# A change to a kernel

A Trainium2 kernel in Tile. Each change is traced through the code before it is run; then its result is given, and at the end why.

## The inputs

The reference program's inputs, by name, type and shape:

~~~text
x: float32 [12500, 128]
src: int32 [212500]
dst: int32 [212500]
edge_weight: float32 [212500]
L0_gnn_W1: float32 [128, 128]
L0_gnn_att_src1: float32 [4, 32]
L0_gnn_att_dst1: float32 [4, 32]
L0_gnn_bias1: float32 [128]
L0_gnn_W2: float32 [128, 128]
L0_gnn_att_src2: float32 [4, 32]
L0_gnn_att_dst2: float32 [4, 32]
L0_gnn_bias2: float32 [128]
L1_gnn_Wm: float32 [257, 128]
L1_gnn_bm: float32 [128]
L1_gnn_W1: float32 [256, 128]
L1_gnn_b1: float32 [128]
L1_gnn_W2: float32 [128, 128]
L1_gnn_b2: float32 [128]
~~~

## The kernel

This version passes the check below. Parts that the changes do not touch are left out, as marked.

~~~python
from contextlib import ExitStack
import numpy as np
import concourse.bass as bass
import concourse.tile as tile
from concourse import mybir
from concourse._compat import with_exitstack
from concourse.bass import ds
F32 = mybir.dt.float32
I32 = mybir.dt.int32
BF = mybir.dt.bfloat16
AF = mybir.ActivationFunctionType
ALU = mybir.AluOpType
PSUM = bass.MemoryType.PSUM
DRAM = bass.MemoryType.DRAM
P = 128
N = 12500
E = 212500
H = 4
C = 32
R = 16
T = 15
S = T * P
Q = 2006
D = Q - 1886
NW = -(-(E + D) // Q)
NT = -(-N // P) + 1
NPAD = NT * P
FRONT = 2 * P
NCH = -(-E // S)
EPAD = -(-(FRONT + NCH * S + S + 2 * R) // P) * P
BIG = 1.0e30
MAGIC = 1.5 * 2.0 ** 23
ROW = P + 2 * H
GROUPS = [1, 2, 2, 3, 3] + [5] * 19
EARLY = 3
TABDVE = list(range(1, 40, 2))
HDVE = [0, 1, 2, 3, 4]
START = 3
CHUNK = 6
HALF = 3
TAB = 8
EDG = 9
FLU = 7
REST = [2, 3, 1]
PEF = {}
FILL = [0, 4, 5, 7, 10, 12]
TURN1 = {-3: [], -2: [], -1: [-1] + [TAB] * 4 + [-1] + [EDG] * 30 + ([TAB] * 4 + [-1]) * 2 + [TAB] * 4,
         0: ([0] + [TAB] * 2) * 3 + ([-1] + [TAB] * 2) * 2 + [0, TAB, TAB, -1, TAB, TAB, 0, TAB, TAB, -1] + [EDG] * 12}
GAT1 = [0, 9, 7, 1, 0, 1, 9, 9, 9, 0, 9, 1, 9, 9, -1, 7, 7, -1, 0, 9, 1, -1, 9, 0, 1, 9, 9, 7, 1, -1, 1, 9]
GAT = [0, 1, 0, 1, 0, 1, -1, -1, 0, 1, -1, 0, 1, 1, -1, 1]
LAST1 = [1, 1, 1, 1, 0, 1, 0, 1, 0, 1, -1, -1, 0, 0, -1, 0, 0, -1, 0, 0, -1, 0, -1, 0, -1, 0] + [-1] * 9
LAST2 = [0, 1, 0, 1, 0, 1, -1, -1, -1, 1, -1, 0, 1, 1, 0, 1, -1, -1, -1, 0, 0, -1, 0, 0, -1, -1, 0, -1, -1,
         0, -1, 0, -1, -1, -1]
SAGE = [1, 0, 1, 0, 0, 1, 0, 0, -1, 0, -1, 0]
@with_exitstack
def body(ctx, tc, xT, xpad, src, dst, ew, W1, W1T, att, bias1, W2, W2T, bias2, Wm, bm, Wu, b1, Wo, b2, out):
    nc = tc.nc
    assert sum(GROUPS) == NW and CHUNK == 2 * HALF and NT % HALF == 0
    cst = ctx.enter_context(tc.tile_pool(name="cst", bufs=1))
    res = ctx.enter_context(tc.tile_pool(name="res", bufs=1))
    gp = ctx.enter_context(tc.tile_pool(name="gp", bufs=4))
    b2p = ctx.enter_context(tc.tile_pool(name="b2p", bufs=2))
    b6p = ctx.enter_context(tc.tile_pool(name="b6p", bufs=6))
    xp = ctx.enter_context(tc.tile_pool(name="xp", bufs=5))
    sp = ctx.enter_context(tc.tile_pool(name="sp", bufs=3))
    dp = ctx.enter_context(tc.tile_pool(name="dp", bufs=1, space=DRAM))
    ps = ctx.enter_context(tc.tile_pool(name="ps", bufs=2, space=PSUM))
    ps1 = ctx.enter_context(tc.tile_pool(name="ps1", bufs=1, space=PSUM))
    tab1 = dp.tile([NPAD, ROW], F32, name="tab1")
    tab2 = dp.tile([NPAD, ROW], F32, name="tab2")
    ytab = dp.tile([NPAD, P], F32, name="ytab")
    zctab = dp.tile([NPAD, 2 * P], F32, name="zctab")
    nc.scalar.preload_act_table_set("natural_log_exp_and_others")
    later = []
    def around(ap, off, n, step=T):
        return bass.AP(tensor=ap.tensor, offset=ap.offset + off, ap=[[step, P], [1, n]])
    def wtile(name, ap, shape, now=False):
        t = cst.tile(shape, F32, name=name)
        if now:
            nc.scalar.dma_start(t, ap)
        else:
            later.append((t, ap))
        return t
    def brow(name, ap):
        return wtile(name, bass.AP(tensor=ap.tensor, offset=ap.offset, ap=[[0, P], [1, P]]), [P, P])
    srcs = res.tile([P, NW, T], I32, name="srcs")
    nc.sync.dma_start(srcs[:, 0, :], around(src, FRONT, T))
    d0 = b2p.tile([P, 1, T + 2], I32, name="d17")
    nc.sync.dma_start(d0[:, 0, :], around(dst, FRONT - 1, T + 2))
    ews = res.tile([P, NW, R], F32, name="ews")
    nc.sync.dma_start(ews[:, 0, :T], around(ew, FRONT, T))
    look = b2p.tile([NW, 2, 2 * P], I32, name="look", tag="rt")
    nc.sync.dma_start(look, bass.AP(tensor=dst.tensor, offset=dst.offset + FRONT - P - D,
                                    ap=[[Q, NW], [Q, 2], [1, 2 * P]]))
    w1t = wtile("w1t", W1T, [P, P], True)
    attc = wtile("attc", att, [P, 4], True)
    w1e = cst.tile([P, ROW], F32, name="w1e")
    nc.scalar.dma_start(w1e[:, :P], W1)
    flags = cst.tile([P, 4 + len(GROUPS)], F32, name="flags")
    nc.vector.memset(flags, 0.0)
    iota1 = cst.tile([P, P], F32, name="iota1")
    nc.gpsimd.iota(iota1, pattern=[[1, P]], base=1, channel_multiplier=0,
                   allow_small_or_imprecise_dtypes=True)
    pcol = cst.tile([P, 1], F32, name="pcol")
    nc.gpsimd.iota(pcol, pattern=[[0, 1]], base=1, channel_multiplier=1,
                   allow_small_or_imprecise_dtypes=True)
    qcol = cst.tile([P, 1], F32, name="qcol")
    nc.gpsimd.iota(qcol, pattern=[[0, 1]], base=-D, channel_multiplier=Q,
                   allow_small_or_imprecise_dtypes=True)
    bmask = cst.tile([P, H], F32, name="bmask")
    nc.vector.memset(bmask, 0.0)
    for h in range(H):
        nc.vector.memset(bmask[h * C:(h + 1) * C, h:h + 1], 1.0)
    place = cst.tile([P, R], F32, name="place")
    nc.gpsimd.iota(place, pattern=[[1, R]], base=1 + T - T // 2, channel_multiplier=R,
                   allow_small_or_imprecise_dtypes=True)
    iotat = cst.tile([P, P], F32, name="iotat")
    nc.gpsimd.iota(iotat, pattern=[[T, P]], base=T, channel_multiplier=0,
                   allow_small_or_imprecise_dtypes=True)
    under = cst.tile([P, R], F32, name="under")
    nc.gpsimd.iota(under, pattern=[[1, R]], base=-(T // 2), channel_multiplier=0,
                   allow_small_or_imprecise_dtypes=True)
    wide = cst.tile([P, P + 2], F32, name="wide")
    nc.gpsimd.iota(wide, pattern=[[1, P + 2]], base=0, channel_multiplier=0,
                   allow_small_or_imprecise_dtypes=True)
    nc.vector.tensor_scalar(wide, wide, pcol, None, op0=ALU.is_equal)
    ident = cst.tile([P, P], F32, name="ident")
    nc.vector.tensor_copy(ident, wide[:, 1:P + 1])
    twice = cst.tile([P, P], F32, name="twice")
    nc.vector.tensor_scalar(twice, ident, 2.0, None, op0=ALU.mult)
    identb = cst.tile([P, P], BF, name="identb")
    nc.vector.tensor_copy(identb, ident)
    ones = cst.tile([P, P], F32, name="ones")
    nc.vector.memset(ones, 1.0)
    eps = cst.tile([P, 1], F32, name="eps")
    nc.vector.memset(eps, 1e-5)
    masks = cst.tile([P, 2], I32, name="masks")
# ... lines 138 to 141 left out
    for i in range(2):
        t = cst.tile([H, P + 1], F32, name=f"csm{i}")
        nc.vector.memset(t[:, 0:1], -BIG)
        csm.append(t)
        t = cst.tile([P, P + 1], F32, name=f"csl{i}")
        nc.vector.memset(t[:, 0:1], -BIG)
        csl.append(t)
    def attention_columns(wt, we, k):
        amat = cst.tile([P, 2, H], F32, name=f"amat{k}")
        for i in range(2):
            nc.vector.tensor_scalar(amat[:, i, :], bmask, attc[:, k + i:k + i + 1], None, op0=ALU.mult)
        pa = ps1.tile([P, 512], F32, name="pa", tag="fin")
        nc.tensor.matmul(pa[:, :2 * H], wt, amat.rearrange("p a h -> p (a h)"), start=True, stop=True)
        nc.vector.tensor_copy(we[:, P:], pa[:, :2 * H])
    attention_columns(w1t, w1e, 0)
    cur = look[:, :, P:P + 1]
    same = b2p.tile([NW, 2, 2, P], F32, name="same", tag="rb")
    nc.vector.tensor_tensor(same.rearrange("w i s p -> w i (s p)"), look, cur.to_broadcast([NW, 2, 2 * P]),
                            op=ALU.is_equal)
    runs = cst.tile([NW, 2, 2], F32, name="runs")
    nc.vector.tensor_reduce(runs, same, axis=mybir.AxisListType.X, op=ALU.add)
    back = cst.tile([NW, 2, 1], F32, name="back")
    nc.vector.tensor_tensor(back, runs[:, :, 0:1], runs[:, :, 1:2], op=ALU.is_le)
    nwf = cst.tile([NW, 2], F32, name="nwf")
    nc.vector.tensor_scalar(nwf[:, :, None], back, -1.0, 1.0, op0=ALU.mult, op1=ALU.add)
    nc.vector.tensor_tensor(nwf[:, :, None], nwf[:, :, None], cur, op=ALU.add)
    nz = cst.tile([NW, 1], F32, name="nz")
    nc.vector.tensor_scalar(nz, pcol[:NW], 1.0, None, op0=ALU.is_gt)
    shift = cst.tile([NW, 2], F32, name="shift")
# ... lines 171 to 173 left out
    wreg = cst.tile([NW, 2], I32, name="wreg")
    nc.vector.tensor_copy(wreg[:, 0:1], nwf[:, 0:1])
    nc.vector.tensor_tensor(wreg[:, 1:2], qcol[:NW], shift[:, 0:1], op=ALU.add)
    nwm1 = cst.tile([NW, 1], F32, name="nwm1")
    nc.vector.tensor_scalar(nwm1, nwf[:, 0:1], -1.0, None, op0=ALU.add)
    pnb = ps1.tile([P, 512], F32, name="pnb", tag="acc")
    nc.tensor.matmul(pnb[:, :NW], nwm1.to_broadcast([NW, P]), ident[:NW, :NW], start=True, stop=True)
    nbc = cst.tile([P, NW], F32, name="nbc")
# ... lines 182 to 191 left out
    def reg(w, i, lo, hi, after):
        if w == 0:
            return 0
        with ExitStack() as st:
            if after is not None:
                st.enter_context(tc.issue_after(after.ins))
            return nc.sync.value_load(wreg[w:w + 1, i:i + 1], min_val=lo, max_val=hi)
    stored = []
    fetched = []
    def node_reg(w):
        return reg(w, 0, 0, N, stored[-2] if len(stored) > 1 else None)
    def base_reg(w):
        return reg(w, 1, w * Q - D - P, w * Q - D + P, fetched[-3] if len(fetched) > 2 else None)
    class Window:
        pass
    every = {n: res.tile([P, NW, T], F32 if n in ("neg", "leadn") else BF, name=n)
             for n in ("dl1", "dle", "neg", "isend", "leadn")}
    every["dlc"] = res.tile([P, NW], F32, name="dlc")
    every["u"] = res.tile([P, NW], F32, name="u")
    def edges(o, d, k, last=None):
        cur, prv, nxt = d[:, :, 1:T + 1], d[:, :, 0:T], d[:, :, 2:T + 2]
        shp = [P, k, T]
        nc.vector.tensor_tensor(o["isend"], cur, nxt, op=ALU.not_equal)
        if last is not None:
            nc.vector.tensor_tensor(o["isend"][:, 0, T - 1:], o["isend"][:, 0, T - 1:], last, op=ALU.max)
        nc.vector.tensor_tensor(o["neg"], cur, prv, op=ALU.is_equal)
# ... lines 218 to 221 left out
        lead = b2p.tile([P, max(GROUPS), T], F32, name="lead")[:, :k]
# ... lines 223 to 230 left out
    def labels(o, d, k, before=None):
        if before is None:
            nc.scalar.activation(o["dl1"], d[:, :, 1:T + 1], AF.Copy)
        else:
            nc.vector.tensor_tensor(o["dl1"], d[:, :, 1:T + 1], before[:, :, None].to_broadcast([P, k, T]),
                                    op=ALU.subtract)
        nc.vector.tensor_tensor(o["dle"], o["dl1"], o["isend"], op=ALU.mult)
        nc.vector.tensor_tensor(o["dlc"], o["u"], o["dl1"][:, :, 0], op=ALU.mult)
    starts = [(gi, sum(GROUPS[:gi]), k) for gi, k in enumerate(GROUPS)]
    waiting = []
    queue = []
    tick = [0]
    ready = []
    def load_edges(gi, w0, k):
        d17 = b2p.tile([P, max(GROUPS), R + 1], I32, name="d17")
        s16 = b2p.tile([P, max(GROUPS), R], I32, name="s16")
        e16 = b2p.tile([P, max(GROUPS), R], F32, name="e16")
        for w in range(w0, w0 + k):
            r = FRONT + base_reg(w)
            nc.sync.dma_start(d17[:, w - w0, :], around(dst, r, R + 1, R))
            nc.sync.dma_start(s16[:, w - w0, :], around(src, r, R, R))
            fetched.append(nc.sync.dma_start(e16[:, w - w0, :], around(ew, r, R, R)))
        waiting.append((gi, w0, k, d17[:, :k], s16[:, :k], e16[:, :k]))
    def make_ready_first():
        o = {n: a[:, :1] for n, a in every.items()}
        minus = cst.tile([P, 1], F32, name="minus")
        nc.vector.memset(minus, -1.0)
        for _ in edges(o, d0, 1):
            pass
        labels(o, d0, 1, minus)
        ready.append(0)
        cur, nxt = d0[:, 0, 1:T + 1], d0[:, 0, 2:]
        x = b2p.tile([P, T], F32, name="mx0")
        y = b2p.tile([P, T], F32, name="my0")
# ... lines 265 to 270 left out
    def make_ready():
        gi, w0, k, d17, s16, e16 = waiting.pop(0)
        ws = slice(w0, w0 + k)
        shp = [P, k, R]
        def tmp(name):
            return b2p.tile([P, max(GROUPS), R], F32, name="m" + name)[:, :k]
        cur, nxt = d17[:, :, :R], d17[:, :, 1:]
        vals = b2p.tile([P, max(GROUPS), R, 3], F32, name="vals")[:, :k]
# ... lines 279 to 307 left out
        d = b2p.tile([P, max(GROUPS), T + 2], F32, name="lab")[:, :k]
        half = R // 2
        def spread(v, h):
            to = b2p.tile([P, half, P], F32, name="to")
            nc.vector.tensor_tensor(to, iotat[:, None, :].to_broadcast([P, half, P]),
                                    t[:, v, h * half:(h + 1) * half, None].to_broadcast([P, half, P]),
                                    op=ALU.is_equal)
            return to
        def move(to_pv, to, vs, h):
            for i in range(half):
                nc.tensor.matmul(to_pv, to[:, i, :], vs[:, h * half + i], start=(h + i == 0),
                                 stop=(h == 1 and i == half - 1), skip_group_check=True)
        room = ps1.tile([P, 512], F32, name="room", tag="room")
        pv = room[:, :k * 3 * R].rearrange("p (v c r) -> p v c r", c=3, r=R)
        pn = room[:, 500:500 + 2 * k].rearrange("p (c v) -> p c v", v=k)
        def put_off(f):
            at = []
            queue.append((f, at))
            return at
        def over(at, n):
            return at and tick[0] - at[0] >= n
        def wait(at, n):
            while not over(at, n):
                yield
        for v in range(k):
            slot = b2p.tile([P, R, R], F32, name="slot")
# ... lines 334 to 336 left out
            vs = b2p.tile([P, R, 3, R], F32, name="vs")
# ... lines 338 to 349 left out
        def ends():
            nc.tensor.matmul(pn[:, 0, :k], wide[:, :P], d[:, :, T], start=True, stop=True)
            nc.tensor.matmul(pn[:, 1, :k], wide[:, 2:], d[:, :, 1], start=True, stop=True)
# ... lines 353 to 355 left out
        for _ in range(REST[2]):
# ... lines 357 to 362 left out
    def all_edges():
        for s in starts[3:] + [None] * 2:
            yield from make_ready()
            if s:
                load_edges(*s)
    def window(w):
        assert w in ready
        o = Window()
        o.w = w
        o.src = srcs[:, w]
        o.dl1, o.dle, o.neg, o.isend, o.leadn = (
            every[n][:, w] for n in ("dl1", "dle", "neg", "isend", "leadn"))
        o.dlc = every["dlc"][:, w:w + 1]
        return o
    def own(layer, w, table):
        nr = node_reg(w)
        hn = b6p.tile([P, ROW], F32, name="hn")
        nc.sync.dma_start(hn, table[ds(nr, P), :])
        xn = None
        if layer == 2:
            xn = b6p.tile([P, P], F32, name="xn")
            nc.sync.dma_start(xn, xpad[ds(nr, P), :])
        return nr, hn, xn
    hns = cst.tile([P, EARLY, ROW], F32, name="hns")
    first = []
    def load_own(w):
        nr = node_reg(w)
        nc.sync.dma_start(hns[:, w, :P], xpad[ds(nr, P), :])
        first.append((nr, hns[:, w], None))
    load_own(0)
    load_edges(*starts[1])
    load_edges(*starts[2])
    for w in range(1, EARLY):
        load_own(w)
    spans = [slice(k, min(k + CHUNK, NT)) for k in range(0, NT, CHUNK)]
    xcs = []
    def load_x(queue):
        c = spans[len(xcs)]
        xc = xp.tile([P, CHUNK * P], F32, name="xc")
        queue.dma_start(xc[:, :(c.stop - c.start) * P], xT[:, c.start * P:c.stop * P])
        xcs.append(xc)
    for _ in range(min(5, len(spans))):
        load_x(nc.scalar)
    def table1():
        def products():
            for ci, c in enumerate(spans):
                st = sp.tile([P, CHUNK, ROW], F32, name="st")
                for k0 in range(0, c.stop - c.start, HALF):
                    pt = ps1.tile([P, 512], F32, name="pt", tag="acc" if k0 else "fin")
                    for k in range(HALF):
                        nc.tensor.matmul(pt[:, k * ROW:(k + 1) * ROW],
                                         xcs[ci][:, (k0 + k) * P:(k0 + k + 1) * P], w1e, start=True, stop=True)
                    yield ci, c, k0, st, pt
        todo = products()
        nxt = next(todo)
        while nxt:
            (ci, c, k0, st, pt), nxt = nxt, next(todo, None)
            n = c.stop - c.start
            to = st[:, k0:k0 + HALF].rearrange("p k r -> p (k r)")
            if (2 * ci + (k0 > 0)) in TABDVE:
                nc.vector.tensor_copy(to, pt[:, :HALF * ROW])
            else:
                nc.scalar.activation(to, pt[:, :HALF * ROW], AF.Copy)
            if k0 + HALF == n:
                rows = tab1[c.start * P:c.stop * P, :].rearrange("(k p) r -> p k r", p=P)
                kept = nc.sync.dma_start(rows, st[:, :n])
                if len(xcs) < len(spans):
                    load_x(nc.sync)
            if ci == min(8, len(spans) - 1) and not k0:
                attention_columns(w2t, w2e, 2)
            yield
        with tc.issue_after(kept.ins):
            for a in later:
                nc.sync.dma_start(*a)
    w2t = wtile("w2t", W2T, [P, P], True)
    w2e = cst.tile([P, ROW], F32, name="w2e")
    nc.scalar.dma_start(w2e[:, :P], W2)
    bias1c = wtile("bias1c", bias1.rearrange("(p o) -> p o", o=1), [P, 1], True)
    bias2b = brow("bias2b", bias2)
    bmr = wtile("bmr", bm.rearrange("(o p) -> o p", o=1), [1, P])
    b2r = wtile("b2r", b2.rearrange("(o p) -> o p", o=1), [1, P])
    wwb = brow("wwb", Wm[2 * P:2 * P + 1, :])
    wsd = wtile("wsd", Wm[0:2 * P, :].rearrange("(k p) f -> p k f", p=P), [P, 2, P])
    wu = wtile("wu", Wu.rearrange("(k p) f -> p k f", p=P), [P, 2, P])
    wo = wtile("wo", Wo, [P, P])
    b1c = wtile("b1c", b1.rearrange("(p o) -> p o", o=1), [P, 1])
    zrow = b2p.tile([P, 2 * P], F32, name="zrow", tag="zc")
    nc.vector.memset(zrow, 0.0)
    for k in range(2):
        rows = slice(NPAD - (k + 1) * P, NPAD - k * P)
        later += [(tab2[rows, :], zrow[:, :ROW]), (ytab[rows, :], zrow[:, :P]), (zctab[rows, :], zrow)]
    beside = []
    def fill(k):
        if beside and k in FILL:
            tick[0] += 1
            next(beside[0], None)
    def flush(k, w):
        if beside and queue and k in PEF and w % PEF[k] == 0:
            go()
    def go():
        f, at = queue.pop(0)
        f()
        at.append(tick[0])
    def all_now(edg):
        while queue:
            go()
        tick[0] += 1
        next(edg, None)
        while queue:
            go()
    def gather(table, win, n):
        g = gp.tile([P, T, ROW], F32, name="g")
        for t in range(T):
            nc.gpsimd.indirect_dma_start(
                out=g[:, t, :n], out_offset=None, in_=table,
                in_offset=bass.IndirectOffsetOnAxis(ap=win.src[:, t:t + 1], axis=0))
        return g
    def to_h(x, k):
        def turned(k0):
            m = min(HALF, k - k0)
            px = ps.tile([P, 512], F32, name="px", tag="rt")
            for i in range(m):
                nc.tensor.transpose(px[:, i * P:(i + 1) * P], x[:, k0 + i, :P], ident)
            xt = b2p.tile([P, HALF * P], F32, name="xt")[:, :m * P]
            nc.scalar.activation(xt, px[:, :m * P], AF.Copy)
            return xt
        nxt = turned(0)
        for k0 in range(0, k, HALF):
            m = min(HALF, k - k0)
            xt, nxt = nxt, turned(k0 + HALF) if k0 + HALF < k else None
            ph = ps.tile([P, 512], F32, name="phx", tag="pe")
            for i in range(m):
                nc.tensor.matmul(ph[:, i * ROW:(i + 1) * ROW], xt[:, i * P:(i + 1) * P], w1e,
                                 start=True, stop=True)
            if k0 // HALF in HDVE:
                nc.vector.tensor_copy(x[:, k0:k0 + m, :], ph[:, :m * ROW].rearrange("p (k r) -> p k r", r=ROW))
            else:
                nc.scalar.activation(x[:, k0:k0 + m, :], ph[:, :m * ROW].rearrange("p (k r) -> p k r", r=ROW),
                                     AF.Copy)
    def split(x7, n):
        v = x7.rearrange("p s h t -> p s (h t)") if len(x7.shape) > 3 else x7
        vi = v.bitcast(I32)
        nc.vector.tensor_tensor(vi[:, 1:3], vi[:, 0:1].to_broadcast([P, 2, n]),
                                masks[:, :, None].to_broadcast([P, 2, n]), op=ALU.bitwise_and)
        if n > H:
            fill(12)
        nc.vector.tensor_tensor(v[:, 3:7:3], v[:, 0:2], v[:, 1:3], op=ALU.subtract)
        return v.bitcast(BF)[:, 0:7:3, 1::2]
    def onehot(r, of, t0, t1):
        k = t1 - t0
        nc.vector.tensor_tensor(r[:, t0:t1], iota1[:, None, :].to_broadcast([P, k, P]),
                                of[:, t0:t1, None].to_broadcast([P, k, P]), op=ALU.is_equal)
    def layernorm(o, r):
        st6 = b2p.tile([P, 6], F32, name="st6")
        nc.vector.bn_stats(st6, r)
        mv = b2p.tile([P, 2], F32, name="mv")
        nc.vector.bn_aggr(mv, st6)
        y = b2p.tile([P, 1], F32, name="y")
        nc.scalar.activation(y, mv[:, 1:2], AF.Ln, bias=eps)
        nc.scalar.activation(y, y, AF.Exp, scale=-0.5)
        v = b2p.tile([P, 1], F32, name="v")
        nc.vector.tensor_scalar(v, mv[:, 1:2], 1e-5, None, op0=ALU.add)
        a = b2p.tile([P, 1], F32, name="nr")
        nc.vector.scalar_tensor_tensor(a, y, y, v, op0=ALU.mult, op1=ALU.mult)
        nc.vector.tensor_scalar(a, a, -0.5, 1.5, op0=ALU.mult, op1=ALU.add)
        nc.vector.tensor_tensor(y, y, a, op=ALU.mult)
        nc.vector.tensor_scalar(o, r, mv[:, 0:1], y, op0=ALU.subtract, op1=ALU.mult)
    def transposed(x, name, func=AF.Copy, **kw):
        pt = ps1.tile([P, 512], F32, name="p" + name, tag="fin")
        nc.tensor.transpose(pt[:, :P], x, ident)
        o = b2p.tile([P, P], F32, name=name)
        nc.scalar.activation(o, pt[:, :P], func, **kw)
        return o
    def self_logits(es, hn):
        z0 = b6p.tile([P, H], F32, name="z0")
        nc.vector.tensor_tensor(z0, hn[:, P:P + H], hn[:, P + H:P + 2 * H], op=ALU.add)
        nc.vector.scalar_tensor_tensor(es, z0, 0.2, z0, op0=ALU.mult, op1=ALU.max)
    def attend(win, g, hn, state=None):
        ax = b6p.tile([P, 7, H], F32, name="ax")
        nc.scalar.activation(ax[:, 0], hn[:, P + H:P + 2 * H], AF.Copy)
        ad3 = split(ax, H)
        if state is None:
            m0 = b6p.tile([P, H], F32, name="es")
            self_logits(m0, hn)
            o0 = hn[:, :P]
        else:
            m0, o0 = state[:, P + H:], state[:, :P]
        yield
        rb = b2p.tile([P, T, P], BF, name="rb")
        rt = b2p.tile([P, T, P], BF, name="rt")
        for q in range(0, T, 8):
            n = min(8, T - q)
            onehot(rb, win.dl1, q, q + n)
            pt = ps.tile([P, 8, P], BF, name="ptr", tag="rt")
# ... lines 557 to 561 left out
        sm = ps1.tile([P, 4, P], F32, name="sm", tag="sm")
        nc.tensor.transpose(sm[:H, 0, :], win.leadn[:, T - 1:].to_broadcast([P, H]), ident)
        p1 = ps.tile([P, T, 3 * H], F32, name="p1", tag="pe")
# ... lines 565 to 567 left out
        pas = b2p.tile([H, P], F32, name="pas")
        nc.scalar.activation(pas, sm[:H, 0, :], AF.Copy)
        n64 = b6p.tile([P, H, T], F32, name="n64")
        nc.scalar.activation(n64, win.neg[:, None, :].to_broadcast([P, H, T]), AF.Copy)
        fx = b2p.tile([P, 7, H + 1, T], F32, name="fx")
        nc.scalar.activation(fx[:, 0, H], win.isend, AF.Copy)
        r = b2p.tile([P, T, P], F32, name="r")
        nc.scalar.activation(r.rearrange("p t e -> p (t e)"), rb.rearrange("p t e -> p (t e)"), AF.Copy)
        yield
        z = b2p.tile([P, H, T], F32, name="z")
# ... lines 578 to 581 left out
        e = b2p.tile([P, H, T], F32, name="e")
# ... lines 583 to 585 left out
        f = b2p.tile([P, H, T], F32, name="f")
# ... lines 587 to 598 left out
        t1 = b2p.tile([P, H, T], F32, name="t1")
# ... lines 600 to 613 left out
        hb = b6p.tile([P, 1], F32, name="hb")
        nc.vector.tensor_scalar(hb, m3[:, H:H + 1], -1.0, BIG, op0=ALU.add, op1=ALU.mult)
        m = b6p.tile([P, H], F32, name="m")
        nc.vector.tensor_reduce(m, m3.rearrange("p (k h) -> p h k", k=3)[:, :H],
                                axis=mybir.AxisListType.X, op=ALU.add)
        mxs = b6p.tile([P, 7, H], F32, name="mxs")
# ... lines 620 to 624 left out
        p2 = ps.tile([P, T, 3 * H], F32, name="p2", tag="pe")
# ... lines 626 to 629 left out
        p2v = b2p.tile([P, H, T], F32, name="p2v")
        nc.vector.tensor_reduce(p2v.rearrange("p h t -> p t h"), p2.rearrange("p t (k h) -> p t h k", k=3),
                                axis=mybir.AxisListType.X, op=ALU.add)
        d = b2p.tile([P, H, T], F32, name="d")
# ... lines 634 to 640 left out
        acc = ps1.tile([P, 512], F32, name="acc", tag="acc")
        def weigh(t0, t1):
            nc.vector.tensor_tensor(gh[:, t0:t1], gh[:, t0:t1],
                                    g[:, t0:t1, P:P + H, None].to_broadcast([P, t1 - t0, H, C]), op=ALU.mult)
        def add(t0, t1):
            for t in range(t0, t1):
                nc.tensor.matmul(acc[:, :P + H], r[:, t, :], g[:, t, :P + H], start=(t == 0), stop=False,
                                 skip_group_check=True)
        so = b2p.tile([P, P + H], F32, name="so")
# ... lines 650 to 661 left out
        nc.vector.tensor_tensor(so[:, :P].rearrange("p (h c) -> p h c", h=H),
                                o0.rearrange("p (h c) -> p h c", h=H),
                                w0[:, :, None].to_broadcast([P, H, C]), op=ALU.mult)
        if state is not None:
            nc.vector.tensor_tensor(w0, w0, state[:, P:P + H], op=ALU.mult)
        add(6, 10)
        yield
        add(10, T)
        nc.tensor.matmul(acc[:, :P + H], twice if win.w else ident, so, start=False, stop=True,
                         skip_group_check=True)
        flush(5, win.w)
        yield acc, mx
    def row_of_2(acc, nr):
        o = normalised(acc)
        yield
        ot = transposed(o, "ot", AF.Relu, bias=bias1c)
        yield
        pf = ps1.tile([P, 512], F32, name="pf", tag="fin")
        nc.tensor.matmul(pf[:, :ROW], ot, w2e, start=True, stop=True)
        row = b2p.tile([P, ROW], F32, name="row")
        nc.scalar.activation(row, pf[:, :ROW], AF.Copy)
        stored.append(nc.sync.dma_start(tab2[ds(nr, P), :], row))
        yield
    def row_of_3(acc, nr, xn):
# ... lines 686 to 688 left out
        zc = b2p.tile([P, 3, P], F32, name="zc")
# ... lines 690 to 692 left out
        pf = ps1.tile([P, 512], F32, name="pf", tag="fin")
        nc.tensor.matmul(pf[:, P:2 * P], zt, wsd[:, 1, :], start=True, stop=True)
        nc.scalar.activation(zc[:, 2, :], pf[:, P:2 * P], AF.Copy)
        nc.sync.dma_start(ytab[ds(nr, P), :], zc[:, 2, :])
        nc.tensor.matmul(pf[:, :P], zt, wsd[:, 0, :], start=True, stop=False)
        nc.tensor.matmul(pf[:, :P], ones[:1], bmr, start=False, stop=True)
        nc.scalar.activation(zc[:, 1, :], pf[:, :P], AF.Copy)
        stored.append(nc.sync.dma_start(zctab[ds(nr, P), :], zc[:, :2].rearrange("p k f -> p (k f)")))
        yield
    def normalised(acc, bias=None):
        den = b6p.tile([P, H], F32, name="den")
# ... lines 704 to 707 left out
        o = b2p.tile([P, P], F32, name="o")
        if bias is None:
            nc.vector.tensor_tensor(o.rearrange("p (h c) -> p h c", h=H),
                                    acc[:, :P].rearrange("p (h c) -> p h c", h=H),
                                    den[:, :, None].to_broadcast([P, H, C]), op=ALU.mult)
        else:
            for h in range(H):
                hc = slice(h * C, (h + 1) * C)
                nc.vector.scalar_tensor_tensor(o[:, hc], acc[:, hc], den[:, h:h + 1], bias[:, hc],
                                               op0=ALU.mult, op1=ALU.add)
        return o
    def message(win, g, t):
        nc.vector.scalar_tensor_tensor(g[:, t, :P], wwb, win.ew[:, t:t + 1], g[:, t, :P],
                                       op0=ALU.mult, op1=ALU.add)
    def running(win, g, t):
        if t + 1 < T:
            message(win, g, t + 1)
        if t:
            nc.vector.scalar_tensor_tensor(g[:, t, :P], g[:, t - 1, :P], win.neg[:, t:t + 1], g[:, t, :P],
                                           op0=ALU.add, op1=ALU.max)
    def largest(win, g, fresh=True):
        nc.scalar.activation(g[:, :, P], ones[:, :T], AF.Copy)
        pm = ps.tile([P, 4, P], F32, name="pm", tag="rt")
        nc.tensor.matmul(pm[:, 0, :], win.leadn[:, T - 1:].to_broadcast([P, P]), ident, start=True, stop=True)
        pas = b2p.tile([P, P], F32, name="pasl", tag="pas")
        nc.scalar.activation(pas, pm[:, 0, :], AF.Copy)
        rc = b2p.tile([P, 1, P], F32, name="rc")
        onehot(rc, win.dlc, 0, 1)
        re = b2p.tile([P, T, P], F32, name="re", tag="r")
        onehot(re, win.dle, 0, 8)
        yield
        onehot(re, win.dle, 8, T)
        yield
        acc = ps1.tile([P, 512], F32, name="acc", tag="acc")
        if fresh:
            message(win, g, 0)
        for t in range(T):
            if fresh:
                running(win, g, t)
            nc.tensor.matmul(acc[:, :P + 1], re[:, t, :], g[:, t, :P + 1], start=(t == 0), stop=(t == T - 1),
                             skip_group_check=True)
            if t % 4 == 3 or t == T - 1:
                yield
        pc = ps1.tile([P, 4, P], F32, name="pc", tag="sm")
        nc.tensor.transpose(pc[:, 0, :], g[:, T - 1, :P], ident)
        yield
        cs = csl[win.w % 2]
        nc.vector.tensor_tensor_scan(cs[:, 1:], pas, pc[:, 0, :], -BIG, op0=ALU.add, op1=ALU.max)
        nc.tensor.transpose(pc[:, 1, :], cs[:, :P], ident)
        yield
        ci = b2p.tile([P, P + 1], F32, name="ci")
        nc.scalar.activation(ci[:, P:], ones[:, :1], AF.Copy)
        nc.scalar.activation(ci[:, :P], pc[:, 1, :], AF.Copy)
        nc.tensor.matmul(pc[:, 2:4, :].rearrange("p k f -> p (k f)")[:, :P + 1], rc[:, 0, :], ci,
                         start=True, stop=True)
        a = b2p.tile([P, P + 1], F32, name="a")
        nc.scalar.activation(a, acc[:, :P + 1], AF.Copy)
        yield
        hb = b6p.tile([P, 1], F32, name="hbl")
        nc.vector.tensor_scalar(hb, pc[:, 3, 0:1], -1.0, BIG, op0=ALU.add, op1=ALU.mult)
        nc.vector.scalar_tensor_tensor(a[:, :P], pc[:, 2, :], hb, a[:, :P], op0=ALU.add, op1=ALU.max)
        yield a
    def row_of_out(a, zc, nr, yo=None, es=None):
        if yo is None:
            nc.vector.scalar_tensor_tensor(a[:, :P], zc[:, 1, :], a[:, P:], a[:, :P], op0=ALU.mult, op1=ALU.add)
        else:
            so = b2p.tile([P, P], F32, name="o")
            nc.vector.scalar_tensor_tensor(so, wwb, es, yo, op0=ALU.mult, op1=ALU.add)
            no = b6p.tile([P, 1], F32, name="no")
            nc.vector.tensor_scalar(no, a[:, P:], -1.0, BIG, op0=ALU.add, op1=ALU.mult)
            nc.vector.scalar_tensor_tensor(a[:, :P], a[:, :P], no, so, op0=ALU.add, op1=ALU.max)
            nc.vector.tensor_tensor(a[:, :P], a[:, :P], zc[:, 1, :], op=ALU.add)
        zt = transposed(zc[:, 0, :], "ztl")
        at = transposed(a[:, :P], "at")
        yield
        po = ps.tile([P, 512], F32, name="po", tag="rt")
        nc.tensor.matmul(po[:, :P], ones[:1], b2r, start=True, stop=False)
        nc.tensor.matmul(po[:, :P], ident, zc[:, 0, :], start=False, stop=False)
        ph = ps1.tile([P, 512], F32, name="ph", tag="fin")
        nc.tensor.matmul(ph[:, :P], wu[:, 0, :], zt, start=True, stop=False)
        nc.tensor.matmul(ph[:, :P], wu[:, 1, :], at, start=False, stop=True)
        ht = b2p.tile([P, P], F32, name="ht")
        nc.scalar.activation(ht, ph[:, :P], AF.Relu, bias=b1c)
        nc.tensor.matmul(po[:, :P], ht, wo, start=False, stop=True)
        yield
        rr = b2p.tile([P, P], F32, name="rr")
        layernorm(rr, po[:, :P])
        stored.append(nc.sync.dma_start(out[ds(nr, P), :], rr))
        yield
    def run(order, last, fetch, stages, others=None):
        got, live = {}, {}
        for i in range(-3, NW + 1):
            for w in range(len(got), min(i + 4, NW)):
                if not others or w < EARLY or i > 0:
                    got[w] = fetch(w)
            turn = order if not last or i < NW - 2 else last if i == NW - 2 else ()
            for lag in TURN1.get(i, turn) if others else turn:
                if lag == TAB:
                    next(others[lag], None)
                    continue
                if lag == EDG:
                    if i > 0:
                        tick[0] += 1
                        next(others[EDG], None)
                    else:
                        all_now(others[EDG])
                    continue
                if lag == FLU:
                    if queue:
                        go()
                    continue
                w = i - lag
                if 0 <= w < NW:
                    if w not in live:
                        while others and w not in ready:
                            all_now(others[EDG])
                        live[w] = stages(w, got[w])
                    next(live[w], None)
            if others and i == 0:
                beside.append(others[EDG])
            if others and not i:
                assert next(others[TAB], 1) == 1
        beside.clear()
        for gen in live.values():
            assert next(gen, live) is live
    def own_z(w):
        nr = node_reg(w)
        yo = None
        if w:
            yo = b6p.tile([P, P], F32, name="yo", tag="xn")
            nc.sync.dma_start(yo, ytab[ds(nr, P), :])
        zc = b6p.tile([P, 2, P], F32, name="zcl", tag="hn")
        nc.sync.dma_start(zc.rearrange("p k f -> p (k f)"), zctab[ds(nr, P), :])
        return nr, zc, yo
    def gat(layer, w, table, mine):
        nr, hn, xn = mine
        win = window(w)
        early = layer == 1 and w < EARLY
        g = gather(xpad, win, P) if early else gather(table, win, ROW)
        if early and w == 1:
            to_h(hns[:, 1:], EARLY - 1)
        for i, step in enumerate(attend(win, g, hn)):
            if step is None:
                yield
            if early and i == 2:
                to_h(g, T)
        acc, _ = step
        yield
        yield from row_of_2(acc, nr) if layer == 1 else row_of_3(acc, nr, xn)
    def sage(w, mine):
        nr, zc, yo = mine
        win = window(w)
        win.ew = ews[:, w]
        for step in largest(win, gather(ytab, win, P)):
            if step is None:
                yield
        yield from row_of_out(step, zc, nr, yo, ews[:, w, T:])
    with tc.manual_schedule(engines={mybir.EngineType.DVE, mybir.EngineType.PE, mybir.EngineType.Activation}):
        aside = table1()
        make_ready_first()
        for _ in range(START):
            next(aside)
        to_h(hns[:, :1], 1)
        run(GAT1, LAST1, lambda w: first[w] if w < EARLY else own(1, w, tab1),
            lambda w, mine: gat(1, w, tab1, mine), {TAB: aside, EDG: all_edges()})
        run(GAT, LAST2, lambda w: own(2, w, tab2), lambda w, mine: gat(2, w, tab2, mine))
        bad = cst.tile([P, 2], F32, name="bad")
        nc.vector.tensor_reduce(bad[:, 0:1], flags, axis=mybir.AxisListType.X, op=ALU.add)
        pb = ps1.tile([P, 512], F32, name="pb", tag="fin")
        nc.tensor.matmul(pb[:, :1], ones, bad[:, 0:1], start=True, stop=True)
        nc.vector.tensor_scalar(bad[:, 1:2].bitcast(I32), pb[:, :1], 1.0, None, op0=ALU.min)
        run(SAGE, None, own_z, sage)
    esrc = dp.tile([EPAD, 1], I32, name="esrc")
    edst = dp.tile([EPAD, 1], I32, name="edst")
    eew = dp.tile([EPAD, 1], F32, name="eew")
    count = dp.tile([NPAD, 1], F32, name="count")
    rank = dp.tile([EPAD, 1], F32, name="rank")
    states = [dp.tile([NPAD, P + 2 * H], F32, name=f"state{i}") for i in (1, 2)]
    states.append(dp.tile([NPAD, P + 1], F32, name="state3"))
    def column(name, ap, dtype):
        t = b2p.tile([P, 1], dtype, name=name)
        nc.sync.dma_start(t, ap.rearrange("(p o) -> p o", o=1) if len(ap.shape) == 1 else ap)
        return t
    def take(name, table, k):
        t = b2p.tile([P, 1], F32, name=name)
        nc.gpsimd.indirect_dma_start(out=t, out_offset=None, in_=table,
                                     in_offset=bass.IndirectOffsetOnAxis(ap=k, axis=0))
        return t
    def put(table, k, t):
        nc.gpsimd.indirect_dma_start(out=table, out_offset=bass.IndirectOffsetOnAxis(ap=k, axis=0),
                                     in_=t, in_offset=None)
    def sort():
        for to, of in ((edst, dst), (esrc, src), (eew, ew)):
            nc.sync.dma_start(to.rearrange("(p k) o -> p (k o)", p=P), of.rearrange("(p k) -> p k", p=P))
        rows = count.rearrange("(k p) o -> k (p o)", p=P)
        n = b2p.tile([P, P], F32, name="n", tag="o")
        nc.vector.memset(n, 0.0)
        nc.sync.dma_start(rows, n[:NT])
        with tc.For_i(FRONT, FRONT + NCH * S, P) as i:
            d = column("d1", dst[ds(i, P)], I32)
            k = b2p.tile([P, 1], I32, name="k1")
            nc.vector.tensor_scalar(k, d, float(NPAD - 1), None, op0=ALU.min)
            kf = b2p.tile([P, 1], F32, name="kf")
            nc.vector.tensor_copy(kf, k)
            before = take("before", count, k)
            pk = ps1.tile([P, 512], F32, name="pk", tag="fin")
            nc.tensor.matmul(pk[:, :P], kf.to_broadcast([P, P]), ident, start=True, stop=True)
            eq = b2p.tile([P, 2, P], F32, name="eq", tag="zc")
            nc.vector.tensor_scalar(eq[:, 0, :], pk[:, :P], kf, None, op0=ALU.is_equal)
            nc.vector.scalar_tensor_tensor(eq[:, 1, :], iota1, pcol, eq[:, 0, :], op0=ALU.is_lt, op1=ALU.mult)
            more = b2p.tile([P, 2], F32, name="more")
# ... lines 919 to 922 left out
        c = b2p.tile([P, P], F32, name="c", tag="o")
        nc.sync.dma_start(c[:NT], rows)
        upto = b2p.tile([P, P], F32, name="upto", tag="ot")
        nc.vector.tensor_tensor_scan(upto[:NT], ones[:NT], c[:NT], 0.0, op0=ALU.mult, op1=ALU.add)
        nc.vector.tensor_tensor(c[:NT], upto[:NT], c[:NT], op=ALU.subtract)
        later = b2p.tile([P, P], F32, name="later", tag="zt")
        nc.vector.tensor_scalar(later, iota1, pcol, None, op0=ALU.is_gt)
        pk = ps1.tile([P, 512], F32, name="pk", tag="fin")
        nc.tensor.matmul(pk[:NT, :1], later[:NT, :NT], upto[:NT, P - 1:], start=True, stop=True)
        nc.vector.tensor_scalar(c[:NT], c[:NT], pk[:NT, :1], float(FRONT), op0=ALU.add, op1=ALU.add)
        nc.sync.dma_start(rows, c[:NT])
        with tc.For_i(FRONT, FRONT + NCH * S, P) as i:
            d = column("d1", dst[ds(i, P)], I32)
            s = column("s1", src[ds(i, P)], I32)
            e = column("e1", ew[ds(i, P)], F32)
            k = b2p.tile([P, 1], I32, name="k1")
# ... lines 939 to 941 left out
            to = b2p.tile([P, 1], I32, name="to")
# ... lines 943 to 946 left out
    def chunks(table, width, once, each):
        with tc.For_i(0, NCH, 1) as c:
            r = FRONT + c * S
            d17 = b2p.tile([P, 1, T + 2], I32, name="d17")
            nc.sync.dma_start(d17[:, 0, :], around(edst, r - 1, T + 2))
            nc.sync.dma_start(srcs[:, 0, :], around(esrc, r, T))
            et = b6p.tile([P, T], F32, name="et")
            nc.sync.dma_start(et, around(eew, r, T))
            lohi = b2p.tile([P, 2], I32, name="lohi")
# ... lines 956 to 962 left out
            for _ in edges(o, d17, 1, ident[:, P - 1:]):
                pass
            win = window(0)
            win.ew = et
            g = gather(table, win, width)
            once(win, g)
            b0 = nc.values_load(lohi[0:1, 0:1], min_val=0, max_val=NT - 1)
            b1 = nc.values_load(lohi[0:1, 1:2], min_val=1, max_val=NT)
            with tc.For_i(b0, b1, 1) as b:
                labels(o, d17, 1, nbc[:, 0:1])
                nc.vector.tensor_scalar(nbc[:, 0:1], nbc[:, 0:1], float(P), None, op0=ALU.add)
                each(win, g, b * P)
    def rows_at(name, ap, nr, width):
        t = b6p.tile([P, width], F32, name=name, tag="hn" if name == "zcl" else name)
        nc.sync.dma_start(t, ap[ds(nr, P), :])
        return t
    def gat_general(layer):
        table, keep = (tab1, tab2)[layer - 1], states[layer - 1]
        with tc.For_i(0, NPAD, P) as nr:
            hn = rows_at("hn", table, nr, ROW)
            st = b2p.tile([P, P + 2 * H], F32, name="gst")
            nc.vector.tensor_copy(st[:, :P], hn[:, :P])
# ... lines 985 to 987 left out
        def each(win, g, nr):
            hn = rows_at("hn", table, nr, ROW)
            old = b2p.tile([P, P + 2 * H], F32, name="gst")
            nc.sync.dma_start(old, keep[ds(nr, P), :])
            g2 = gp.tile([P, T, ROW], F32, name="g2", tag="g")
            nc.scalar.activation(g2, g, AF.Copy)
            for step in attend(win, g2, hn, old):
                pass
            acc, mx = step
            new = b2p.tile([P, P + 2 * H], F32, name="gst2")
            nc.vector.tensor_copy(new[:, :P + H], acc[:, :P + H])
            nc.vector.tensor_copy(new[:, P + H:], mx)
            nc.sync.dma_start(keep[ds(nr, P), :], new)
            for _ in (row_of_2(acc, nr) if layer == 1 else
                      row_of_3(acc, nr, rows_at("xn", xpad, nr, P))):
                pass
        chunks(table, ROW, lambda win, g: None, each)
    def sage_general():
        keep = states[2]
        zs = b2p.tile([P, P + 1], F32, name="a")
# ... lines 1008 to 1011 left out
        def once(win, g):
            message(win, g, 0)
            for t in range(T):
                running(win, g, t)
        def each(win, g, nr):
            old = b2p.tile([P, P + 1], F32, name="ci")
            nc.sync.dma_start(old, keep[ds(nr, P), :])
            zc = rows_at("zcl", zctab, nr, 2 * P).rearrange("p (k f) -> p k f", f=P)
            for a in largest(win, g, fresh=False):
                pass
            no = b6p.tile([P, 1], F32, name="hb")
            nc.vector.tensor_scalar(no, a[:, P:], -1.0, BIG, op0=ALU.add, op1=ALU.mult)
# ... lines 1024 to 1028 left out
            for _ in row_of_out(a, zc, nr):
                pass
        chunks(ytab, P, once, each)
    with tc.If(nc.values_load(bad[0:1, 1:2].bitcast(I32), min_val=0, max_val=1) > 0):
        sort()
# ... lines 1034 to 1036 left out
def kernel(x, src, dst, edge_weight, L0_gnn_W1, L0_gnn_att_src1, L0_gnn_att_dst1, L0_gnn_bias1, L0_gnn_W2,
# ... lines 1038 to 1042 left out
    def padded(a, fill_front, fill_tail):
        f = np.full((FRONT,), fill_front, a.dtype)
        t = np.full((EPAD - FRONT - E,), fill_tail, a.dtype)
        return np.concatenate([f, a, t])
# ... lines 1047 to 1070 left out
    for name, a in arrays.items():
        feed[f"in_{name}_dram"] = a
        args[name] = nc.dram_tensor(f"in_{name}_dram", a.shape, mybir.dt.from_np(a.dtype),
                                    kind="ExternalInput").ap()
    args["out"] = nc.dram_tensor("out_dram", (NPAD, P), F32, kind="ExternalOutput").ap()
# ... lines 1076 to 1080 left out
~~~

## The check

Each version is built for the chip and then run in the instruction-level simulator with its race detector on. The run must end, and the outputs must be finite and agree with the reference within bounds. A version can fail by a data race, a semaphore race, a deadlock, NaN or inf, wrong values, a read of memory that it has not written, or a refusal by the build. The simulator fills memory that was never written with NaN and refuses most reads of bytes that still belong to an earlier tile. Tile gives a tile its slot at its first write; tiles of one tag take their slots in the order in which the code first writes them, while other ready work may be reordered; a deadlock over slots is found when the kernel is built. The race detector takes semaphore waits and drains, with what follows from them, as order. Queue order serves between TensorE's matmuls and transposes, except in the row-tile case below; on another engine it does not order a compute instruction's write after an earlier compute instruction's read, whatever the distance. It also counts as data races, when nothing orders them, two engines on one PSUM bank and 32-partition quadrant, reads included; two matmuls from different row tiles of one tiling mode into one bank and quadrant; and two Pool instructions in which different Q7 cores both read or both write the same 16 partitions, the cores being counted from each operand's start partition. A wait on an engine's compute instruction covers its earlier compute instructions. Most reads of SBUF or PSUM bytes last written under another tensor's name are refused, padding included.

## Change 1, to the kernel above

~~~diff
--- before.py
+++ after.py
@@ -31,11 +31,11 @@
 BIG = 1.0e30
 MAGIC = 1.5 * 2.0 ** 23
 ROW = P + 2 * H
-GROUPS = [1, 2, 2, 3, 3] + [5] * 19
+GROUPS = [1,1,2,2,3,3]+[5]*18+[4]
 EARLY = 3
-TABDVE = list(range(1, 40, 2))
-HDVE = [0, 1, 2, 3, 4]
-START = 3
+TABDVE = [2,5,8,11,14,17,20,23,26,29,32]
+HDVE = [0,2,4]
+START = 1
 CHUNK = 6
 HALF = 3
 TAB = 8
@@ -44,8 +44,12 @@
 REST = [2, 3, 1]
 PEF = {}
 FILL = [0, 4, 5, 7, 10, 12]
-TURN1 = {-3: [], -2: [], -1: [-1] + [TAB] * 4 + [-1] + [EDG] * 30 + ([TAB] * 4 + [-1]) * 2 + [TAB] * 4,
-         0: ([0] + [TAB] * 2) * 3 + ([-1] + [TAB] * 2) * 2 + [0, TAB, TAB, -1, TAB, TAB, 0, TAB, TAB, -1] + [EDG] * 12}
+T1M = [-1, 9, 9, 9, 9, 9, 8, 9, 9, 9, 9, 8, 9, 9, 8, 9, 7, 8, 9, 7, 8, 9, 8, 9, 8, 9, 9, 7, 8, 9, 9, 8, 9, 9, 9, 9, 9, -1, 8, 8, -1, 8, 8, -1, 8, 8]
+T10 = [-1, 9, 9, 9, 9, 9, 8, 9, 9, 9, 9, 8, 9, 9, 8, 9, 7, 8, 9, 7, 8, 0, 9, 9, 8, 9, 7, 9, 7, 8, 0, 9, 9, 9, 7, 8, 0, 9, 9, 9, 9, 9, 9, 9, 8, 0, -1, -1, 8, 0, -1]
+T11 = [-1, 0, 9, 7, 1, 0, 1, 9, 9, 9, 0, 9, 1, 9, 9, 9, 9, 9, -1, 7, 7, 0, 9, 9, 9, 9, 9, 1, -1, 9, 0, 9, 9, 9, 1, 9, 9, 7, 1, -1, 1, 9]
+T12 = [-1, 0, 9, 7, 1, 0, 1, 9, 9, 9, 0, 9, 1, 9, 9, 9, 9, 9, -1, 7, 7, 0, 9, 9, 9, 9, 9, 1, -1, 9, 0, 9, 9, 9, 1, 9, 9, 7, 1, -1, 1, 9]
+T13 = [0, 9, 7, 1, 0, 1, 9, 9, 9, 0, 9, 1, 9, 9, -1, 7, 7, -1, 0, 9, 1, -1, 9, 0, 1, 9, 9, 7, 1, -1, 1, 9]
+FROM = 1
 GAT1 = [0, 9, 7, 1, 0, 1, 9, 9, 9, 0, 9, 1, 9, 9, -1, 7, 7, -1, 0, 9, 1, -1, 9, 0, 1, 9, 9, 7, 1, -1, 1, 9]
 GAT = [0, 1, 0, 1, 0, 1, -1, -1, 0, 1, -1, 0, 1, 1, -1, 1]
 LAST1 = [1, 1, 1, 1, 0, 1, 0, 1, 0, 1, -1, -1, 0, 0, -1, 0, 0, -1, 0, 0, -1, 0, -1, 0, -1, 0] + [-1] * 9
@@ -798,19 +802,20 @@
         got, live = {}, {}
         for i in range(-3, NW + 1):
             for w in range(len(got), min(i + 4, NW)):
-                if not others or w < EARLY or i > 0:
+                if not others or w < EARLY or i > EARLY - 2:
                     got[w] = fetch(w)
             turn = order if not last or i < NW - 2 else last if i == NW - 2 else ()
-            for lag in TURN1.get(i, turn) if others else turn:
+            if others:
+                turn = {-1: T1M, 0: T10, 1: T11, 2: T12, 3: T13}.get(i, turn)
+                if i == FROM:
+                    beside.append(others[EDG])
+            for lag in turn:
                 if lag == TAB:
                     next(others[lag], None)
                     continue
                 if lag == EDG:
-                    if i > 0:
-                        tick[0] += 1
-                        next(others[EDG], None)
-                    else:
-                        all_now(others[EDG])
+                    tick[0] += 1
+                    next(others[EDG], None)
                     continue
                 if lag == FLU:
                     if queue:
@@ -823,10 +828,9 @@
                             all_now(others[EDG])
                         live[w] = stages(w, got[w])
                     next(live[w], None)
-            if others and i == 0:
-                beside.append(others[EDG])
-            if others and not i:
-                assert next(others[TAB], 1) == 1
+            if others and i == EARLY - 2:
+                for _ in others[TAB]:
+                    pass
         beside.clear()
         for gen in live.values():
             assert next(gen, live) is live
~~~

### Trace

**Step 1. The hunks in order.**
- `GROUPS` gets 25 entries instead of 24. It touches `starts`, `flags`, and the slots of `d17`, `s16`, `e16`.
- `TABDVE` and `HDVE` move PSUM evacuations of `pt` and `ph` between DVE and Activation. `START` falls from 3 to 1.
- `TURN1` goes. `T1M`, `T10`, `T11`, `T12`, `T13` and `FROM` come in. They set the order of window steps, table steps (8), edge steps (9) and flushes (7).
- `run`: the fetch gate becomes `i > EARLY - 2`, `beside.append` moves to the top of i = 1, EDG no longer calls `all_now`, and the table is drained after i = 1 instead of being asserted finished after i = 0. PSUM tags `fin` and `acc` (one slot each) are touched.

**Step 2. Groups.** NW = ceil(212620 / 2006) = 106. The new sum is 1+1+2+2+3+3 = 12, plus 90, plus 4, giving 106, so the assert holds. `starts[1]` and `starts[2]` are loaded first. `all_edges` then makes 22 + 2 = 24 `make_ready` calls for 24 waiting groups. `flags` is sized by `len(GROUPS)`.

**Step 3. Turns -3 and -2.** The dictionary has no such keys, so `.get(i, turn)` gives `GAT1` where the old table gave an empty list. Does a window run with a bad index? At i = -3, lags -1, 0, 1 give w = -2, -3, -4. At i = -2 they give -1, -2, -3. `if 0 <= w < NW` skips all of them. What remains is 12 edge steps and 4 flushes per turn. The generator starts early, with its loads already issued by `load_edges(*starts[1])`.

**Step 4. Steps per window.** `GAT1` gives a window 4 steps at lag -1, 5 at lag 0 and 7 at lag 1, so 16 in all. T1M holds four -1 (window 0). T10 holds five 0 (window 0) and four -1 (window 1). T11 holds seven 1, five 0 and four -1, and T12 the same. T13 equals `GAT1`. Each window still gets 16.

**Step 5. Is a window entered before its edges are ready?** `while others and w not in ready: all_now(others[EDG])` forces it, queue flush included. The inside of `make_ready` is partly left out, so its tick waits cannot be read line by line, but this loop also raises `tick`.

**Step 6. Is tab1 read before it is written?** Windows 0 to 2 gather from `xpad`. Window 3 begins with the first -1 of T12 at i = 2. `got[3..5]` are fetched at i = 2 since `2 > 1`. The drain runs at the end of i = 1, so every store into `tab1` precedes these reads in the code and Tile orders them. That closes on the drain loop.

**Step 7. The drain's late place: what is held meanwhile?** `table1` works one product ahead: `(ci, c, k0, st, pt), nxt = nxt, next(todo, None)`. After n calls, products 0 to n-1 are evacuated, while product n sits in PSUM without its copy issued. Its tag is `"acc" if k0 else "fin"`: odd products hold `acc`, even ones `fin`. Each tag has one slot (`ps1`, bufs=1). There are 33 products.

Counting calls:
- START: n = 1.
- T1M: nine 8s before its second -1, then 2+2+2. n = 16, product 16 in `fin`.
- T10: five 8s before the first 0 (n = 21), two before the second 0 (23), one before the third (24), one before the fourth (25), one before the fifth (26).
- T11: no 8 at all.

So through the whole of i = 1, product 26 (ci = 13, k0 = 0) holds `fin`, and its copy is emitted only in the drain after T11. 26 is in `TABDVE`, so that copy is on DVE.

**Step 8. Does anything want `fin` during T11?** `row_of_2` does, twice: `transposed(o, "ot", ...)` takes `tag="fin"`, then `pf` does. When does window 0 reach it? All 16 steps must exhaust the generator (`assert next(gen, live) is live`). After `transposed` come a yield, then `pf`, then another yield, so the transpose runs no later than step 15. The yields hidden in `attend` prevent an exact number. Steps 10 to 16 of window 0 are the seven 1s of T11. Step 15 is the sixth of these, in the tail `7, 1, -1, 1, 9`. Were it step 9, product 26 would be held just the same.

For an earlier step, the old schedule gives a hint: products in `acc` were outstanding there through step 8, and `add` needs `acc`, with `normalised` and the transpose further steps on. A transpose inside T11 is therefore the strong reading.

**Step 9. Can the holder be released anyway?** The transpose's first write to `fin` waits for the release of product 26, which is the DVE copy. `tc.manual_schedule` covers DVE, PE and Activation, so the copy keeps its place in DVE order, after all DVE work of T11. Does any of that DVE work need PE work behind the transpose?

The last -1 in T11 is window 2's fourth step and follows step 15 of window 0. In `gat`, `if early and i == 2: to_h(g, T)` comes after the third yield, so it executes on exactly the fourth call, and window 2 is early (2 < 3). `to_h` issues PE transposes into `px`, an Activation copy, PE matmuls into `ph`, and for pieces 0, 2, 4 `nc.vector.tensor_copy(x[:, k0:k0 + m, :], ph...)`.

The cycle is:
- PE stands at window 0's transpose, wanting `fin`.
- DVE stands at `to_h`'s copy, wanting `ph`, which PE issues after that transpose.
- The copy that frees `fin` stands behind that DVE copy.

`tc.manual_schedule` covers PE too, so PE does not pass the transpose. Activation is stuck too, at the `ot` read.

**Step 10. Did the old order avoid this?** There START was 3, and table calls came in fours and twos, so n stayed odd and the held product was in `acc`. 3 + 16 + 16 calls exhausted the table before i = 1, and the assert checked it. Here neither holds, so the fault comes from the change.

**Step 11. Remaining places.** `beside` active from i = 1 matches the old effect. `HDVE` and `TABDVE` choose between two engines that may both read PSUM. `attention_columns(w2t, w2e, 2)` runs in iteration 16, where `fin` has just been copied out and product 17 is in `acc`, so it closes.

**Step 12. Weighing.** The one fault found is the single `fin` slot held by product 26 across T11 while window 0's `row_of_2` needs it, with its release behind DVE work that depends on the blocked PE. It does not depend on timing. A slot cycle should be found while building, before any race or value could show. The remaining doubt is the hidden yields in `attend`. The forecast is a deadlock.

Verdict before the run: it deadlocks (chance of passing: 7 in 100).

### Result

The version deadlocked.

~~~text
DeadlockException: Deadlock detected!
Tile pot_1356 (needed by I-1357, InstMatmult from kernel.py::536) is waiting for a slot of tag 'fin' of pool 'ps1' (bufs=1); all of that tag's slots are held by pt_986.
If the tiles on a line above must be live at the same time, raise bufs= for their tag or give some of them another tag.
  line 1080, in kernel: with tile.TileContext(nc) as tc:
~~~

## Trying a fix

Steps 7 to 9 found it. `pt_986` is the look-ahead product 26 in `fin`. `pot_1356` is the tile of `transposed` in `row_of_2`, and I-1357 at line 536 its PE transpose. No 8 in `T11` frees that one slot. All 33 products must be copied out before window 0's ninth step: seven more 8s in `T10`.

~~~diff
--- before.py
+++ after.py
@@ -46,5 +46,5 @@
 FILL = [0, 4, 5, 7, 10, 12]
 T1M = [-1, 9, 9, 9, 9, 9, 8, 9, 9, 9, 9, 8, 9, 9, 8, 9, 7, 8, 9, 7, 8, 9, 8, 9, 8, 9, 9, 7, 8, 9, 9, 8, 9, 9, 9, 9, 9, -1, 8, 8, -1, 8, 8, -1, 8, 8]
-T10 = [-1, 9, 9, 9, 9, 9, 8, 9, 9, 9, 9, 8, 9, 9, 8, 9, 7, 8, 9, 7, 8, 0, 9, 9, 8, 9, 7, 9, 7, 8, 0, 9, 9, 9, 7, 8, 0, 9, 9, 9, 9, 9, 9, 9, 8, 0, -1, -1, 8, 0, -1]
+T10 = [-1, 9, 9, 9, 9, 9, 8, 9, 9, 9, 9, 8, 9, 9, 8, 9, 7, 8, 9, 7, 8, 0, 9, 9, 8, 9, 7, 9, 7, 8, 0, 9, 9, 9, 7, 8, 0, 9, 9, 9, 9, 9, 9, 9, 8, 0, -1, -1, 8, 8, 8, 8, 8, 8, 8, 8, 0, -1]
 T11 = [-1, 0, 9, 7, 1, 0, 1, 9, 9, 9, 0, 9, 1, 9, 9, 9, 9, 9, -1, 7, 7, 0, 9, 9, 9, 9, 9, 1, -1, 9, 0, 9, 9, 9, 1, 9, 9, 7, 1, -1, 1, 9]
 T12 = [-1, 0, 9, 7, 1, 0, 1, 9, 9, 9, 0, 9, 1, 9, 9, 9, 9, 9, -1, 7, 7, 0, 9, 9, 9, 9, 9, 1, -1, 9, 0, 9, 9, 9, 1, 9, 9, 7, 1, -1, 1, 9]
~~~

The table stands at 25 calls after window 0's eighth step; eight 8s bring it to 33, so no product holds `fin` or `acc` from its ninth step on, and the late drain only issues the `later` transfers. The passing kernel also had product 29 in `acc` at step 8 and product 31 after it, so step 8 does not open `acc`. The remaining risk is a second fault in the new edge order, whose left-out lines cannot be checked. Chance of passing: 76 in 100.

The patched version passed the check.

The pass confirms that finishing the table in `T10` removes the deadlock, and that no second fault fails the check; the patched version was not run on a chip. It cures the fault by issuing the copies of products 26 to 32 before window 0's ninth step; the change had left all seven to the drain after `T11`. "must be copied out before window 0's ninth step" is too strong: the copy that frees `fin` must not stand behind DVE work that depends on the waiting transpose, and the look-ahead products must close no such cycle over `acc` either. Draining at the end of i = 0 is untested.

## Why change 1 failed

The rule comes from the code and the message: under `tc.manual_schedule` a one-slot tag must not be wanted while its holder's release is ordered behind work that depends on the waiter. Before the change, `START = 3` and `TURN1` made 3 + 16 + 16 = 35 table calls before i = 1, enough for 33 products. At window 0's ninth step 33 calls had been made and no product was held.

On a chip. The build stops while the instructions are being ordered, so no program exists and nothing reaches a chip.

The trace in hindsight. The forecast was right. Steps 7 to 9 decided it: the count n = 26, the held `fin` and the cycle through the DVE copy.

Recounted and correct: 15 and 10 table calls, 33 products, 16 steps per window, and 12 edge steps with 4 flushes in `GAT1`.

Step 8 rested on the hidden yields of `attend` for the place of the transpose. The message settles that the transpose's tile meets a held `pt`; it prints neither the turn, nor the number of the product, nor which DVE instruction waits. The number 26 comes from the count of calls, and the wait in `to_h` from the order of the code. Step 5 rested on left-out lines of `make_ready`; the patched version keeps the new groups and edge order and passes, which bears it out.

To carry over. When a hand-written turn table for a generator that runs one product ahead is changed, count the calls to find which one-slot PSUM tag is still held at each pause, and check that no window step in the pause wants that tag while the copy that frees it stands, in its engine's order, behind work that depends on that step.
